# A change to a kernel

A Trainium2 kernel in raw Bass. Each change is traced through the code before it is run; then its result is given, and at the end why.

## The inputs

From the reference program:

~~~python
kernel_name = 'mk_gps_d1_gnn_r8_9af66a'
~~~

The reference program's inputs, by name, type and shape:

~~~text
x: float32 [12500, 256]
src: int32 [200000]
dst: int32 [200000]
edge_weight: float32 [200000]
L0_gnn_W_l: float32 [256, 256]
L0_gnn_b_l: float32 [256]
L0_gnn_W_r: float32 [256, 256]
L0_mix_Wq: float32 [256, 256]
L0_mix_Wk: float32 [256, 256]
L0_mix_Wv: float32 [256, 256]
L0_mix_Wm: float32 [256, 256]
L0_mix_W1: float32 [512, 512]
L0_mix_W2: float32 [512, 256]
L0_mix_g1: float32 [256]
L0_mix_b1: float32 [256]
L0_mix_g2: float32 [256]
L0_mix_b2: float32 [256]
L0_ffn_attention_mask: float32 [8, 1, 1, 512]
L0_ffn_wr: float32 [256, 1]
L0_ffn_br: float32 [1]
L0_ffn_w1: float32 [256, 1024]
L0_ffn_b1: float32 [1024]
L0_ffn_w2: float32 [1024, 256]
L0_ffn_b2: float32 [256]
~~~

## The kernel

This version passes the check below. Parts that the changes do not touch are left out, as marked.

~~~python
import numpy as np
import concourse.bass as bass
from concourse import mybir
from contextlib import ExitStack
f32 = mybir.dt.float32
f16 = mybir.dt.float16
f32r = mybir.dt.float32r
i32 = mybir.dt.int32
ALU = mybir.AluOpType
ACT = mybir.ActivationFunctionType
AX = mybir.AxisListType
P = 128
N, D, E = 12500, 256, 200000
NBLK = -(-N // P)
NPAD = NBLK * P
LASTROWS = N - (NBLK - 1) * P
NSUP = NBLK // 2
# ... lines 18 to 28 left out
PADNODE = NPAD - 1
# ... lines 30 to 32 left out
LN_EPS, ATT_EPS = 1e-5, 1e-6
HF = 4 * D
KK = max(1, N // 2) - 1
NSEL = -(-KK // P)
LASTSEL = KK - (NSEL - 1) * P
DIGIT = 4
HALFD = 16 // DIGIT
NDIG = 2 * HALFD
CAND = (1 << DIGIT) - 1
PCH = 14
NPCH = NBLK // PCH
CHALF = (NPCH - NPCH // 2, NPCH // 2)
FSTEPS = -(-NSEL // 2)
FSLOTS = 3
BPB = 7
LNS, LNT = 4, 3
# ... lines 49 to 58 stand in the diff
assert NSUP % GCH == 0 and 0 < LASTC < P and KG * 3 == RING and MG == RING and MFULL % 2 == 0
def past(i, k):
    return not isinstance(i, int) or i >= k
def steps(eng, body, n, unroll, tail=0):
    for i in range(min(unroll, n)):
        body(i, i, 0)
    end = (n - tail) // unroll
    if end > 1:
        with eng.Fori(1, end) as j:
            for s in range(unroll):
                body(j * unroll + s, s, j)
    for i in range(max(end, 1) * unroll, n):
        body(i, i % unroll, i // unroll)
def base_rows(i, done):
    n = done
    if i >= GCH + 4 and i % 6 != 5 and GCH * (done // GCH) + GCH + 4 <= i:
        n += 1
    return range(done, n)
def alone(eng, stood):
    eng.sem_inc(stood, 1)
class Chain:
    def __init__(self, eng, sem):
        self.eng, self.sem, self.base, self.n = eng, sem, 0, 0
    def at(self, base):
        self.base, self.n = base, 0
    def link(self, ins):
        self.n += 1
        ins.then_inc(self.sem, 1)
        self.eng.wait_ge(self.sem, self.base + self.n)
def build(nc, x, src, dst, W_l, b_l, W_r, Wq, Wk, Wv, Wm, W1, W2, g1, b1, g2, b2, wr, br, w1, fb1, w2, fb2, out):
    ds = bass.ds
    ctx = ExitStack()
    with ctx:
        def sb(name, shape, dt=f32):
            return ctx.enter_context(nc.sbuf_tensor(name, shape, dt))
        def sem(name):
            return ctx.enter_context(nc.semaphore(name))
        xtab = nc.dram_tensor("xtab", (NPAD, 2 * D), f16, kind="Internal").ap()
# ... lines 97 to 103 stand in the diff
            return t.rearrange("(b p) c -> p b c", p=P)[:, ds(i, n) if not isinstance(i, int) else slice(i, i + n), :]
        def turned(t, i):
            return t[ds(i, 1) if not isinstance(i, int) else slice(i, i + 1), :, :].rearrange("o p c -> p (o c)")
        def flat(v):
            return v.rearrange("p a b -> p (a b)")
        with nc.sbuf_tensor("agg", [P, NBLK, AGW], f32) as agg:
            pass
# ... lines 111 to 117 stand in the diff
        wq_s = sb("wq_s", [P, 2, D])
        wkv_s = sb("wkv_s", [P, 2, 2 * D])
        with nc.sbuf_tensor("lin_raw", [P, 2 * D + LRING * 4 * D], f32r) as lin_raw:
            pass
        wm_s = sb("wm_s", [P, 2, D])
        w1_s = sb("w1_s", [P, 4, 2 * D])
        w2_s = sb("w2_s", [P, 4, D])
        wlT = sb("wlT", [P, 2, D])
        wrT = sb("wrT", [P, 2, D])
        dstF = sb("dstF", [P, NG, TPG])
        srcI = sb("srcI", [P, NG, TPG], i32)
        rstd = sb("rstd", [P, NBLK])
        nmr = sb("nmr", [P, NBLK])
        res_s = sb("res_s", [P, NBLK])
        res_b = sb("res_b", [P, NBLK])
# ... lines 133 to 151 left out
        onehot = sb("onehot", [P, OHN, TPG, P], f16)
# ... lines 153 to 159 left out
        stats = sb("stats", [P, BPB, 6])
        mv = sb("mv", [P, BPB, 2])
        small = sb("small", [P, 64])
        work = sb("work", [P, 7184])
        edges_i = work[:, 0:2 * CH * GE].bitcast(i32).rearrange("p (a c e) -> p a c e", a=2, c=CH)
        edges_f = work[:, 0:2 * CH * GE].rearrange("p (a c e) -> p a c e", a=2, c=CH)
        wlr_n = work[:, 2 * CH * GE:2 * CH * GE + 4 * D].rearrange("p (a n) -> p a n", n=D)
# ... lines 167 to 185 left out
        ffw_in = sem("ffw_in")
# ... lines 187 to 200 left out
        ln_xn = sem("ln_xn")
# ... lines 202 to 204 left out
        ln_hi = sem("ln_hi")
        ln_lo = sem("ln_lo")
        ln_tab = sem("ln_tab")
        res_set = sem("res_set")
        ln_out = [sem(f"ln_out{i}") for i in range(LNT)]
        own_dve = sem("own_dve")
# ... lines 211 to 258 left out
        r_out = [sem(f"r_out{i}") for i in range(2)]
# ... lines 260 to 267 left out
        g_in = [sem(f"g_in{i}") for i in range(GRING)]
# ... lines 269 to 276 left out
        g_base = sem("g_base")
        base_first = sem("base_first")
        base_out = sem("base_out")
# ... lines 280 to 292 left out
        f_wh = sem("f_wh")
# ... lines 294 to 306 left out
        ln_x = [part(allsums, m * BPB * D, (BPB, D)) for m in range(NBATCH)]
        ln_t = [gath_raw[:, s * BPB * D:(s + 1) * BPB * D].bitcast(f16).rearrange("p (b c) -> p b c", c=2 * D)
                for s in range(LNT)]
        ln_ve, ln_rc = (small[:, a:a + BPB] for a in (32, 56))
# ... lines 311 to 313 left out
        kx = [part(work, 512 * s, (2, D)) for s in range(3)]
        kxn = part(work, 1536, (2, D))
        kxT = [part(work, 2048 + 512 * s, (2, SB)) for s in range(3)]
        kmin = part(work, 3584, (2, D))
        kk_s = part(work, 4096, (2, D))
        vaug = part(work, 4608, (2, 2, P + 1))
        qmin = part(work, 5136, (2, SB))
        qout = [part(work, 5648 + 512 * s, (2, SB)) for s in range(3)]
        mx = [part(work, 512 * s, (2, D)) for s in range(2)]
        mxT = [part(work, 1024 + 512 * s, (2, SB)) for s in range(2)]
        mq = [part(work, 2048 + 512 * s, (2, SB)) for s in range(2)]
        mmsgT = part(work, 3072, (2, SB))
        mynT = part(work, 3584, (2, SB))
        mmsg = myn = part(work, 4096, (2, D))
        mh1 = part(work, 4608, (4, SB))
        mr = [part(work, 5632 + 512 * s, (2, D)) for s in range(2)]
        gr = [part(work, 512 * s, (2, D)) for s in range(4)]
        glin = [part(lin_raw, 2 * D + 4 * D * s, (2, 2 * D)) for s in range(LRING)]
        gma = [part(work, 2048 + 512 * s, (2, D)) for s in range(2)]
        gaT = [part(work, 3072 + 512 * s, (2, SB)) for s in range(2)]
# ... lines 334 to 341 left out
        lin_h = [part(flat(wkv_s[:, :, :]), 512 * s, (2, D)).bitcast(f32r) for s in range(2)]
        lin_l = [wq_s[:, :, :], part(work, 6656, (2, D))]
        raw_i = work[0:1, 3584:3584 + 2 * NG].bitcast(i32)
        raw_f = work[0:1, 5648:5648 + 2 * NG].rearrange("o (g k) -> o g k", k=2)
        raw_c, raw_n = (work[0:1, a:a + NG - 1] for a in (6480, 5136))
        pool2 = agg[:, :, :].rearrange("p b c -> p (b c)")
        pool2r = split_raw[:, :, :].rearrange("p b c -> p (b c)")
        topk = dstF[:, :, :].rearrange("p g t -> p (g t)")
        s_tab = part(topk, 0, (HALFD, 16))[:, :, 0:CAND]
        s_unit = part(topk, 64, (HALFD, 16))[:, :, 0:CAND]
        s_cand, s_next, s_counts, s_got = (topk[:, a:a + CAND] for a in (128, 144, 160, 176))
        s_found, s_prefix, s_left, s_above = (topk[:, a:a + 1] for a in (192, 193, 194, 195))
        s_key, s_half = (topk[:, a:a + NBLK].bitcast(i32) for a in (300, 400))
        s_hi, s_low, s_over, s_keys = (topk[:, a:a + NBLK] for a in (500, 600, 700, 800))
        s_rk, s_rcol, s_rpos = (topk[:, a:a + NBLK].bitcast(i32) for a in (900, 1000, 1100))
        s_blk, s_lan = (topk[:, a:a + NSEL] for a in (1200, 1264))
        topk16 = srcI[:, :, :].rearrange("p g t -> p (g t)").bitcast(f16)
        iota16, tri16, ones16 = (topk16[:, a:a + P] for a in (0, 128, 256))
        col16, blk16 = topk16[:, 384:384 + NSEL], topk16[:, 448:448 + NBLK]
        s_eq, s_gt, s_sel, s_ties = (topk16[:, a:a + NBLK] for a in (576, 704, 832, 960))
# ... lines 362 to 370 stand in the diff
        f_xh = [part(pool2r, 5120 + 512 * k, (2, SB)) for k in range(FSLOTS)]
        f_xl = [part(pool2r, 14848 + 512 * k, (2, SB)) for k in range(FSLOTS)]
        fo = [part(pool2, 6656 + 512 * k, (2, D)) for k in range(FSLOTS)]
        fh = part(pool2, 8192, (HF // P, SB))
        f_junk = part(pool2, 10240, (2, D))
        fw1_s = part(pool2, 10752, (2, HF))
        fw2_s = part(pool2, 10752 + 2 * HF, (HF // P, D))
        fh_h = part(pool2r, 16384, (HF // P, SB))
        fw1_h = part(pool2r, 20480, (2, HF))
        fw2_h = part(pool2r, 20480 + 2 * HF, (HF // P, D))
        fh_l = part(pool2r, 8192, (HF // P, SB))
        fw1_l = part(pool2r, 10752, (2, HF))
        fw2_l = part(pool2r, 10752 + 2 * HF, (HF // P, D))
        def seg_values(eng, etype, g0, n):
            table = bnd[0:1, :, :].rearrange("o g k -> o (g k)")
            ap = table[0:1, 3 * g0:3 * g0 + 3 * n] if isinstance(g0, int) else table[0:1, ds(g0 * 3, 3 * n)]
            _, v = nc.values_load_multi_w_load_instructions(
                ap, engines=[etype], min_val=0, max_val=NBLK,
                skip_runtime_bounds_check_because="block numbers of node numbers below NPAD")
# ... lines 390 to 411 left out
                       (g2_s[:, :], g2.unsqueeze(0).to_broadcast([P, D])),
                       (b2_s[:, :], b2.unsqueeze(0).to_broadcast([P, D])),
                       (fb2_s[:, :], fb2.unsqueeze(0).to_broadcast([P, D])),
                       (wr_s[:, :], wr.rearrange("d o -> o d").to_broadcast([P, D])),
                       (br_s[:, :], br.unsqueeze(0).to_broadcast([P, 1])),
                       (g1_s[:, :], g1.rearrange("(c p) -> p c", p=P)),
                       (b1_s[:, :], b1.rearrange("(c p) -> p c", p=P)),
                       (fb1_s[:, :], fb1.rearrange("(c p) -> p c", p=P))]
        def bcast(v, n, w=D):
            return v.unsqueeze(1).to_broadcast([P, n, w])
        block = ctx.enter_context(nc.Block())
        @block.sync
        def _(e):
            def ln_load(m):
                e.dma_start(ln_x[m], rows(x, m * BPB, BPB)).then_inc(ln_x_in[m % LNS], 16)
# ... lines 427 to 432 stand in the diff
                e.dma_start(edges_i[:, a, 0:CH - 1, :],
                            t[0:(CH - 1) * P * GE].rearrange("(c p e) -> p c e", p=P, e=GE)).then_inc(edges_in, 16)
            e.wait_ge(edges_pad, 2)
            o = (CH - 1) * P * GE
            for a, t in ((0, src), (1, dst)):
                e.dma_start(edges_i[0:LASTC, a, CH - 1, :],
                            t[o:FULLG * GE].rearrange("(p e) -> p e", e=GE)).then_inc(edges_in, 16)
                e.dma_start(edges_i[LASTC:LASTC + 1, a, CH - 1, 0:RESTE],
                            t[FULLG * GE:E].rearrange("(p e) -> p e", p=1)).then_inc(edges_in, 16)
            ln_load(2)
            ln_load(3)
            e.dma_start(wlr_n[:, 0:2, :], W_l.rearrange("(c p) n -> p c n", p=P)).then_inc(wlr_in, 16)
            e.dma_start(wlr_n[:, 2:4, :], W_r.rearrange("(c p) n -> p c n", p=P)).then_inc(wlr_in, 16)
            for m in range(NBATCH):
# ... lines 447 to 453 stand in the diff
            e.wait_ge(tr_ps, 2 * CH + 2)
            for i in range(2):
                e.dma_start(kx[i], rows(x, 2 * i)).then_inc(k_x_in[i], 16)
            e.wait_ge(bnd_out, 16)
            e.dma_start(raw_i, bounds_d[0:NG, :].rearrange("(o g) k -> o (g k)", o=1)).then_inc(bnd_in, 16)
            with nc.allow_non_contiguous_dma("a few hundred biases"):
                for to, of in later_loads:
                    e.dma_start(to, of).then_inc(wts_in, 16)
            def k_io(i, s, j):
                if not (isinstance(i, int) and i >= NSUP - 2):
                    if past(i, 1):
                        e.wait_ge(k_xn, i)
                    e.dma_start(kx[(s + 2) % 3], rows(x, 2 * i + 4)).then_inc(k_x_in[(s + 2) % 3], 16)
                e.wait_ge(k_xnT, i + 1)
                e.dma_start(turned(xt_d, i), flat(kxT[s])).then_inc(xt_out[s], 16)
                e.wait_ge(k_Q, i + 1)
                e.dma_start(turned(q_d, i), flat(qout[s])).then_inc(q_out[s], 16)
# ... lines 471 to 475 left out
            def m_load(i, s):
                e.dma_start(mx[s], rows(x, 2 * i)).then_inc(m_x_in[s], 16)
                e.dma_start(flat(mq[s]), turned(q_d, i)).then_inc(m_q_in[s], 16)
            def m_load_xT(i, s):
                e.dma_start(flat(mxT[s]), turned(xt_d, i)).then_inc(m_xT_in[s], 16)
            m_load(0, 0)
            m_load_xT(0, 0)
            def l_store(i, s):
                e.wait_ge(l_lo, i + 1)
                to = turned(lin_d, i)
                e.dma_start(to[:, 0:2 * D], flat(lin_h[s].bitcast(f32))).then_inc(l_out[s], 16)
                e.dma_start(to[:, 2 * D:4 * D], flat(lin_l[s])).then_inc(l_out[s], 16)
            def m_io(i, s, j):
                if not (isinstance(i, int) and i == NSUP - 1):
                    if past(i, 1):
                        e.wait_ge(m_xs, i)
                        e.wait_ge(m_nd_ps, i)
# ... lines 493 to 499 stand in the diff
                    m_load_xT(i + 1, 1 - s)
                if past(i, 2):
# ... lines 502 to 511 stand in the diff
            for k in range(2):
                e.wait_ge(r_out[k], 16 * (GRING // 2))
            for i in range(GRING):
# ... lines 515 to 525 stand in the diff
                        e.wait_ge(r_out[k], 16 * len(range(k, NSUP, 2)))
# ... lines 527 to 540 stand in the diff
            e.dma_start(fw2_s, w2.rearrange("(k p) n -> p k n", p=P)).then_inc(ffw_in, 16)
            e.wait_ge(coef_set, 1)
            e.dma_start(coef_d.rearrange("(p b) k -> p (b k)", p=P), flat(gcoef)).then_inc(coef_out, 16)
            for s in range(FSLOTS):
                e.wait_ge(f_out[s], 32 * len(range(s, FSTEPS - 1, FSLOTS)) + (16 if (FSTEPS - 1) % FSLOTS == s else 0))
        @block.gpsimd
        def _(e):
            e.memset(edges_i[:, 0, CH - 1, :], 0).then_inc(edges_pad, 1)
            e.memset(edges_i[:, 1, CH - 1, :], PADNODE).then_inc(edges_pad, 1)
            e.memset(ones[:, :], 1.0).then_inc(cst, 1)
            e.memset(ident[:, :], 0.0).then_inc(cst, 1)
            e.wait_ge(cst, 2)
            e.affine_select(out=ident[:, :], in_=ident[:, :], compare_op=ALU.not_equal, fill=1.0,
                            base=0, pattern=[[-1, P]], channel_multiplier=1).then_inc(cst, 1)
            e.affine_select(out=tri[:, :], in_=ones[:, :], compare_op=ALU.is_gt, fill=0.0,
                            base=0, pattern=[[1, P]], channel_multiplier=-1).then_inc(cst, 1)
            hm = headm[:, :].rearrange("p (h d) -> p h d", d=DH)
            e.affine_select(out=hm, in_=ones[:, :].rearrange("p (h d) -> p h d", d=DH), compare_op=ALU.is_ge, fill=0.0,
                            base=0, pattern=[[-DH, P // DH], [0, DH]], channel_multiplier=1).then_inc(cst, 1)
            e.wait_ge(cst, 5)
            e.affine_select(out=hm, in_=hm, compare_op=ALU.is_ge, fill=0.0,
                            base=DH - 1, pattern=[[DH, P // DH], [0, DH]], channel_multiplier=-1).then_inc(cst, 1)
            e.affine_select(out=lastvalid[:, :], in_=ones[:, 0:1], compare_op=ALU.is_gt, fill=0.0,
                            base=LASTROWS, pattern=[[0, 1]], channel_multiplier=-1).then_inc(cst, 1)
            e.iota(iotaf[:, :], pattern=[[1, P]], base=0, channel_multiplier=0,
                   allow_small_or_imprecise_dtypes=True).then_inc(cst, 1)
            e.iota(blkbase[:, :], pattern=[[P, NBLK + 1]], base=0, channel_multiplier=0,
                   allow_small_or_imprecise_dtypes=True).then_inc(cst, 1)
            e.iota(pcol[:, :], pattern=[[0, 1]], base=0, channel_multiplier=1,
                   allow_small_or_imprecise_dtypes=True).then_inc(cst, 1)
            e.wait_ge(edges_in, 96)
# ... lines 572 to 578 stand in the diff
            ln_sent(e, NBATCH)
            e.memset(gath[:, :, 2 * D:2 * D + 1], 1.0).then_inc(ones_set, 1)
            for g in range(NG):
                s = g % RING
                if g >= RING:
                    e.wait_ge(grp_used, g - RING + 1)
                    alone(e, stood)
                for t in range(TPG):
                    if g * TPG + t >= NG * TPG - GPAD:
                        continue
                    e.indirect_dma_start(
                        out=gath[:, TPG * s + t, 0:2 * D], out_offset=None, in_=xtab[:, :],
                        in_offset=bass.IndirectOffsetOnAxis(ap=srcI[:, g, t:t + 1], axis=0)
                    ).then_inc(rows_in[s], 16)
            e.wait_ge(l_ps, NSUP)
# ... lines 594 to 596 left out
            for i in range(NSUP):
# ... lines 598 to 600 left out
                e.dma_start(flat(glin[i % LRING]), turned(lin_d, i)).then_inc(lin_in[i % LRING], 16)
            e.wait_ge(s_idx, 1)
            e.wait_ge(base_first, 16 * NFIRST)
            e.wait_ge(base_out, 16 * (NSUP - NFIRST))
# ... lines 605 to 637 left out
        def _(e):
# ... lines 639 to 643 left out
            e.reg_mov(full, 0)
            held, before, since = (e.alloc_register(f"dve_{n}") for n in ("held", "before", "since"))
            e.reg_mov(held, 0)
            e.reg_mov(since, 0)
            v.memset(nought[:, :], 0.0).then_inc(seg_done, OHN)
            def ln_stats(m):
                own.at(3 * m)
                e.wait_ge(ln_x_in[m % LNS], 16 * (m // LNS) + 16)
                for k in range(BPB):
                    last = v.bn_stats(stats[:, k, :], ln_x[m][:, k, :])
                own.link(last)
                alone(e, stood)
                for k in range(BPB):
                    last = v.bn_aggr(mv[:, k, :], stats[:, k, :])
                own.link(last)
# ... lines 659 to 664 stand in the diff
                                       op0=ALU.mult, op1=ALU.mult).then_inc(ln_tab, 1)
            def ln_low(m):
# ... lines 667 to 672 stand in the diff
                v.tensor_copy(dstF[:, c * P:c * P + n, :],
# ... lines 674 to 682 stand in the diff
            v.tensor_reduce(lo_hi[:, :, 1], edges_f[:, 1, :, :], AX.X, ALU.max).then_inc(bnd_found, 1)
            e.wait_ge(bnd_found, 2)
            v.tensor_copy(small_i[:, 0:2 * CH], small[:, 48:48 + 2 * CH]).then_inc(bnd_whole, 1)
            e.wait_ge(bnd_whole, 1)
            v.tensor_scalar(small_i[:, 0:2 * CH], small_i[:, 0:2 * CH], 7, None, ALU.arith_shift_right
                            ).then_inc(bnd_ready, 1)
            for c in range(CH):
                dst_chunk(c)
            e.wait_ge(tr_ps, 2 * CH + 2)
            v.tensor_copy(wlT[:, :, :], bank(0)).then_inc(tr_ev, 1)
            v.tensor_copy(wrT[:, :, :], bank(1)).then_inc(tr_ev, 1)
            e.wait_ge(ln_tab, NBATCH)
            v.tensor_scalar(res_s[:, :], rstd[:, :], 2.0, 1.0, ALU.mult, ALU.add).then_inc(res_set, 1)
            v.tensor_scalar(res_b[:, :], nmr[:, :], 2.0, None, ALU.mult).then_inc(res_set, 1)
            e.wait_ge(bnd_found, 2)
            v.memset(vaug[:, :, :, P:P + 1], 1.0).then_inc(k_ones, 1)
            e.wait_ge(cst, 10)
            e.wait_ge(agg_zero, NBATCH)
# ... lines 701 to 710 left out
            tab.link(v.scalar_tensor_tensor(out=raw_n, in0=hi[:, 0:NG - 1], scalar=1.0, in1=lo[:, 1:NG],
                                            op0=ALU.add, op1=ALU.subtract))
            tab.link(v.tensor_tensor(raw_n, raw_n, raw_c, ALU.mult))
            tab.link(v.tensor_tensor(bnd[:, 1:NG, 1], raw_n, lo[:, 1:NG], ALU.add))
            tab.link(v.scalar_tensor_tensor(out=raw_n, in0=hi[:, 0:NG - 1], scalar=float(NBLK), in1=raw_c,
                                            op0=ALU.subtract, op1=ALU.mult))
# ... lines 717 to 800 left out
            own_m = 3 * NBATCH
            def m_end(i, s, ch):
# ... lines 803 to 808 left out
                v.tensor_tensor(mr[s], h2, mr[s], ALU.add).then_inc(m_r, 1)
# ... lines 810 to 814 left out
            def l_low(i, s):
                e.wait_ge(l_hi, i + 1)
                v.tensor_tensor(lin_l[s].bitcast(f32r), lin_l[s], lin_h[s].bitcast(f32), ALU.subtract).then_inc(l_lo, 1)
# ... lines 818 to 857 left out
            last_two = [(i, own_m + 10 * NSUP - 10 + 5 * k) for k, i in enumerate((NSUP - 2, NSUP - 1))]
            for t, g in enumerate(tail):
# ... lines 860 to 883 left out
            for r in range(HALFD):
                step = float(1 << (16 - DIGIT * (r + 1)))
                v.tensor_scalar(s_tab[:, r, :], iotaf[:, 1:CAND + 1], step, None, ALU.mult)
# ... lines 887 to 890 left out
            v.tensor_scalar(col16, iotaf[:, 0:NSEL], -64.0, None, ALU.add)
            v.tensor_copy(blk16, iotaf[:, 0:NBLK]).then_inc(s_tab_set, 1)
            def g_sum(i):
                x = gx[i]
                e.wait_ge(g_in[i % GRING], 16 * (i // GRING) + 16)
                e.wait_ge(g_ps, i + 1)
                v.scalar_tensor_tensor(out=x, in0=bank(GP[i % GBANKS]), scalar=0.0, in1=gr[i % GRING],
# ... lines 898 to 934 left out
            own.link(v.tensor_scalar(small[:, 0:1], lastvalid[:, :], 1.0, 3.4e38, ALU.subtract, ALU.mult))
# ... lines 936 to 951 left out
            def search(keys, first):
                v.memset(s_prefix, 0.0)
                own.link(v.tensor_copy(s_cand, s_tab[:, 0, :]))
                for r in range(HALFD):
                    n = first + r
                    for h in range(2):
                        o, w = PCH * sum(CHALF[:h]), PCH * CHALF[h]
                        v.tensor_tensor(s_ge[:, o:o + w, :], keys[:, o:o + w].unsqueeze(2).to_broadcast([P, w, CAND]),
                                        bcast(s_cand, w, CAND), ALU.is_ge).then_inc(s_cnt, 1)
                    if r + 1 < HALFD:
                        v.tensor_scalar(s_next, s_tab[:, r + 1, :], s_prefix, None, ALU.add)
                    if n == 0:
                        coefficients()
                    e.wait_ge(s_tot, n + 1)
                    own.link(v.tensor_reduce(s_counts, part(ps[:, BA, :], 0, (PCH, CAND)).rearrange("p b k -> p k b"),
                                             AX.X, ALU.add))
                    own.link(v.tensor_scalar(s_got, s_counts, float(KK), None, ALU.is_ge, ALU.add,
                                             accum_out=s_found))
                    if r + 1 < HALFD:
                        own.link(v.scalar_tensor_tensor(out=s_cand, in0=s_unit[:, r, :], scalar=s_found, in1=s_next,
# ... lines 972 to 978 stand in the diff
            own.link(v.scalar_tensor_tensor(out=s_keys, in0=s_hi, scalar=s_prefix, in1=s_low,
                                            op0=ALU.is_equal, op1=ALU.mult))
            own.link(v.scalar_tensor_tensor(out=s_keys, in0=s_keys, scalar=-1.0, in1=s_over,
                                            op0=ALU.add, op1=ALU.add))
            search(s_keys, HALFD)
            v.tensor_scalar(s_gt, s_keys, s_prefix, None, ALU.is_gt, ALU.add, accum_out=s_above)
            v.tensor_scalar(s_eq, s_keys, s_prefix, None, ALU.is_equal).then_inc(s_cnt, 1)
            def ranked(n):
                e.wait_ge(s_tot, n)
                v.tensor_copy(s_held, ps[0:NBLK, BB, 0:P]).then_inc(s_cnt, 1)
                e.wait_ge(s_tot, n + 1)
            ranked(NDIG + 1)
            own.link(v.tensor_scalar(s_left, ps[:, BA, 0:1], -1.0, float(KK), ALU.mult, ALU.add))
            own.link(v.scalar_tensor_tensor(out=s_ties, in0=ps[:, BC, 0:NBLK], scalar=s_left, in1=s_eq,
                                            op0=ALU.is_lt, op1=ALU.mult))
            v.tensor_tensor(s_sel, s_ties, s_gt, ALU.add).then_inc(s_cnt, 1)
            ranked(NDIG + 3)
            own.link(v.scalar_tensor_tensor(out=s_rk, in0=s_sel, scalar=-8192.0, in1=ps[:, BC, 0:NBLK],
                                            op0=ALU.mult, op1=ALU.add))
            v.tensor_scalar(s_rcol, s_rk, 7, None, ALU.arith_shift_right)
# ... lines 999 to 1005 stand in the diff
                    e.wait_ge(s_mm, c - 1)
                v.tensor_tensor(s_is[k], bcast(col16, PCH, NSEL), s_col[:, b].unsqueeze(2).to_broadcast([P, PCH, NSEL]),
                                ALU.is_equal).then_inc(s_in_col, 1)
                v.tensor_tensor(s_oh[k], bcast(iota16, PCH, P), s_pos[:, b].unsqueeze(2).to_broadcast([P, PCH, P]),
                                ALU.is_equal)
                e.wait_ge(s_in_col, c + 1)
                v.tensor_tensor(s_pc[k][:, :, NSEL:2 * NSEL], s_is[k], blk16[:, b].unsqueeze(2).to_broadcast([P, PCH, NSEL]),
                                ALU.mult).then_inc(s_a, 1)
            e.wait_ge(s_mm, NPCH)
            own.link(v.tensor_scalar(s_blk, ps[:, BD, NSEL:2 * NSEL], float(P), None, ALU.mult))
            v.tensor_scalar(s_lan, ps[:, BD, 0:NSEL], float(NBLK), None, ALU.mult)
            own.link(v.tensor_tensor(sel_idx[:, :, 0], s_blk, ps[:, BD, 0:NSEL], ALU.add))
            v.tensor_tensor(sel_idx[:, :, 1], s_lan, ps[:, BD, NSEL:2 * NSEL], ALU.add).then_inc(s_idx, 1)
            e.wait_ge(f_wh, 2)
            v.tensor_tensor(fw1_l, fw1_s, fw1_h.bitcast(f32), ALU.subtract).then_inc(f_wl, 1)
            v.tensor_tensor(fw2_l, fw2_s, fw2_h.bitcast(f32), ALU.subtract).then_inc(f_wl, 1)
            def f_low_x(i, s):
                e.wait_ge(f_xT_h, i + 1)
                if past(i, FSLOTS):
                    e.wait_ge(f_h_ps, 4 * (i - FSLOTS + 1))
                v.tensor_tensor(f_xl[s], bank(BA), f_xh[s].bitcast(f32), ALU.subtract).then_inc(f_xT, 1)
            def f_norm(i, s, j):
                n = 1 if isinstance(i, int) and i == FSTEPS - 1 else 2
                e.wait_ge(f_in[s], 64 * j + 32 * n)
                for u in range(n):
                    last = v.tensor_scalar(frow[s][:, u, 0:D], frow[s][:, u, D:2 * D], fco[s][:, u, 0:1], fco[s][:, u, 1:2],
                                           ALU.subtract, ALU.mult)
# ... lines 1033 to 1035 left out
            def f_body(i, s, j):
# ... lines 1037 to 1039 left out
                for h in range(4):
                    e.wait_ge(f_hh, 4 * i + h + 1)
                    c = slice(2 * h, 2 * h + 2)
                    v.tensor_tensor(fh_l[:, c, :], fh[:, c, :], fh_h[:, c, :].bitcast(f32), ALU.subtract).then_inc(f_h, 1)
# ... lines 1044 to 1047 left out
                e.wait_ge(f_y_ps, i + 1)
                v.tensor_tensor(f_junk[:, 0:n, :], bank(BF)[:, 0:n, :], bcast(fb2_s[:, :], n), ALU.add).then_inc(f_yb, 1)
                e.wait_ge(f_yb, i + 1)
                if past(i, FSLOTS):
                    e.wait_ge(f_out[s], 32 * j)
                for u in range(n):
                    last = v.scalar_tensor_tensor(out=fo[s][:, u, :], in0=f_junk[:, u, :], scalar=fco[s][:, u, 2:3],
                                                  in1=frow[s][:, u, D:2 * D], op0=ALU.mult, op1=ALU.add)
                last.then_inc(f_o, 1)
            steps(e, f_body, FSTEPS, FSLOTS, 2)
        @block.scalar
        def _(e):
            a = nc.scalar
            own = Chain(e, own_act)
            def src_chunk(c):
                n = min(P, NG - c * P)
# ... lines 1064 to 1085 stand in the diff
            def xn_of(to, of, i, done):
                for u in range(2):
                    k = 2 * i + u
                    c = slice(k, k + 1) if isinstance(k, int) else ds(k, 1)
                    last = a.activation(to[:, u, :], of[:, u, :], ACT.Identity, bias=nmr[:, c], scale=rstd[:, c])
                last.then_inc(done, 1)
            e.wait_ge(ln_tab, NBATCH)
            e.wait_ge(k_x_in[0], 16)
            xn_of(kxn, kx[0], 0, k_xn)
            e.wait_ge(k_xT_ps, 1)
            a.activation(kxT[0], bank(BA), ACT.Copy).then_inc(k_xnT, 1)
            def k_body(i, s, j):
                more = not (isinstance(i, int) and i == NSUP - 1)
                s1 = (s + 1) % 3
                if more:
# ... lines 1101 to 1108 left out
                for u in range(2):
                    last = a.activation(vaug[:, u, :, 0:P], bank(BD)[:, u, :].rearrange("p (c n) -> p c n", c=2),
                                        ACT.Copy)
                if not more:
                    for c in range(2):
                        last = a.activation(vaug[:, 1, c, P:P + 1], lastvalid[:, :], ACT.Copy)
                last.then_inc(k_v, 1)
                if more:
# ... lines 1117 to 1120 left out
                    a.activation(kxT[s1], bank(BA), ACT.Copy).then_inc(k_xnT, 1)
# ... lines 1122 to 1130 left out
            def m_normed(to, of, k, base, done):
                own.at(base)
                own.link(a.activation(ln_f2[k], ln_c2[k], ACT.Sqrt))
                for u in range(2):
                    last = a.activation(ln_b2[k][:, u:u + 1], ln_ng[k][:, u:u + 1], ACT.Copy,
# ... lines 1136 to 1141 left out
            def l_high(i, s):
                e.wait_ge(l_ev, i + 1)
                a.activation(lin_h[s], lin_l[s], ACT.Copy).then_inc(l_hi, 1)
# ... lines 1145 to 1147 left out
            def m_body(i, s, j):
# ... lines 1149 to 1153 left out
                a.activation(mmsgT, bank(BB), ACT.Copy).then_inc(m_msgT, 1)
# ... lines 1155 to 1162 left out
                if past(i, 2):
                    e.wait_ge(r_out[s], 16 * j)
                for u in range(2):
                    k = 2 * i + u
                    c = slice(k, k + 1) if isinstance(k, int) else ds(k, 1)
                    last = a.activation(mr[s][:, u, :], mx[s][:, u, :], ACT.Identity, bias=res_b[:, c], scale=res_s[:, c])
# ... lines 1169 to 1174 left out
            a.activation(ident_r, ident[:, :], ACT.Copy).then_inc(g_id, 1)
            l_high(NSUP - 1, (NSUP - 1) % 2)
            m_norm2(NSUP - 1, 4 * NSUP - 2)
            def g_means(i, s):
                for u in range(2):
                    c = ds(2 * i + u, 1) if not isinstance(i, int) else slice(2 * i + u, 2 * i + u + 1)
                    last = a.activation(gma[s][:, u, :], agg[:, c, 0:D], ACT.Copy, scale=rcnt[:, c])
                last.then_inc(g_ma, 1)
            def g_turned(i, s):
# ... lines 1184 to 1186 left out
                a.activation(gaT[s], bank(G_T[s]), ACT.Copy).then_inc(g_aT, 1)
# ... lines 1188 to 1200 left out
            g_turned(0, 0)
            g_means(2, 0)
            g_turned(1, 1)
            made = 0
            for i in range(NSUP):
                if i + 2 < NSUP:
                    g_turned(i + 2, i % 2)
                if i + 3 < NSUP:
                    e.wait_ge(g_T_ps, i + 2)
                    g_means(i + 3, 1 - i % 2)
                if i % GCH == 1 and i > GCH:
                    g_root(i // GCH - 1)
                for p in base_rows(i, made):
                    g_out(p)
                    made += 1
# ... lines 1216 to 1229 stand in the diff
                    e.wait_ge(f_h_ps, 4 * (i - FSLOTS + 1))
                a.activation(f_xh[s], bank(BA), ACT.Copy).then_inc(f_xT_h, 1)
            f_copy(0, 0)
            def f_high(i, h):
                e.wait_ge(f_g, 4 * i + h + 1)
                a.activation(fh_h[:, 2 * h:2 * h + 2, :], fh[:, 2 * h:2 * h + 2, :], ACT.Copy).then_inc(f_hh, 1)
            def f_body(i, s, j):
                for h in range(4):
                    e.wait_ge(f_h_ps, 4 * i + h + 1)
                    if past(i, 1):
                        e.wait_ge(f_y_ps, i)
                    for c in (2 * h, 2 * h + 1):
                        last = a.activation(fh[:, c, :], bank(BB + h)[:, c % 2, :], ACT.Gelu_apprx_tanh,
                                            bias=fb1_s[:, c:c + 1])
                    last.then_inc(f_g, 1)
# ... lines 1245 to 1249 left out
        def _(e):
# ... lines 1251 to 1303 left out
            e.wait_ge(agg_zero, NBATCH)
# ... lines 1305 to 1417 left out
            for k, g in enumerate(tail):
# ... lines 1419 to 1431 left out
            def g_linear(i):
# ... lines 1433 to 1436 left out
                for k in range(2):
                    t.matmul(flat(to), ident_r, glin[i % LRING][:, k, :], start=k == 0, stop=False, skip_group_check=True)
# ... lines 1439 to 1454 left out
            for r in range(NDIG):
                for c in range(NPCH):
                    if c in (0, CHALF[0]):
                        e.wait_ge(s_cnt, 2 * r + 1 + (c > 0))
                    last = t.matmul(ps[:, BA, 0:PCH * CAND], ones16, flat(s_ge[:, c * PCH:(c + 1) * PCH, :]),
# ... lines 1460 to 1471 left out
            for c in range(NPCH):
                e.wait_ge(s_a, c + 1)
                e.wait_ge(s_lane, c + 1)
                for k in range(PCH):
                    last = t.matmul(ps[:, BD, 0:2 * NSEL], s_oh[c % 2][:, k, :], s_pc[c % 2][:, k, :],
                                    start=c == 0 and k == 0, stop=c == NPCH - 1 and k == PCH - 1, skip_group_check=True)
                last.then_inc(s_mm, 1)
            e.wait_ge(ffw_in, 32)
# ... lines 1480 to 1489 left out
            def split_products(to, left, right, start, stop):
                for k, (l, r) in enumerate(((0, 0), (0, 1), (1, 0))):
# ... lines 1492 to 1494 left out
            def f_body(i, s, j):
# ... lines 1496 to 1498 left out
                for o_ in range(HF // P):
                    if past(i, 1) and o_ % 2 == 0:
                        e.wait_ge(f_g, 4 * i - 3 + o_ // 2)
                    for c in range(2):
                        cols = slice(o_ * P, (o_ + 1) * P)
                        last = split_products(bank(BB + o_ // 2)[:, o_ % 2, :],
                                              [w[:, c, cols] for w in (fw1_h, fw1_l)],
# ... lines 1506 to 1513 left out
                for u in range(n):
                    for c in range(HF // P):
                        if u == 0 and c % 2 == 0:
                            e.wait_ge(f_h, 4 * i + c // 2 + 1)
                        last = split_products(bank(BF)[:, u, :], [h_[:, c, u * P:(u + 1) * P] for h_ in (fh_h, fh_l)],
                                              [w[:, c, :] for w in (fw2_h, fw2_l)], c == 0, c == HF // P - 1)
# ... lines 1520 to 1526 left out
def kernel(**inputs):
# ... lines 1528 to 1531 left out
    for name, key in _INS.items():
        a = np.ascontiguousarray(inputs[key])
        if name == "x":
            padded = np.zeros((NPAD, D), a.dtype)
# ... lines 1536 to 1538 left out
        args[name] = nc.dram_tensor(f"{name}_in", a.shape, mybir.dt.from_np(a.dtype), kind="ExternalInput").ap()
    args["out"] = nc.dram_tensor("out_rows", (NPAD, D), f32, kind="ExternalOutput").ap()
# ... lines 1541 to 1543 left out
~~~

## The check

Each version is built for the chip and then run in the instruction-level simulator with its race detector on. The run must end, and the outputs must be finite and agree with the reference within bounds. A version can fail by a data race, a semaphore race, a deadlock, NaN or inf, wrong values, a read of memory that it has not written, or a refusal by the build. The simulator fills memory that was never written with NaN and refuses most reads of bytes that still belong to an earlier tile.

## Change 1, to the kernel above

~~~diff
--- before.py
+++ after.py
@@ -49,10 +49,11 @@
 OHN = 4
 GPAD = (NG * GE - E) // P
 NBATCH = NBLK // BPB
+LASTCUT = ((0, 4), (4, BPB))
 GROW = 2 * D + 4
 GRING, GBANKS, LRING = 4, 4, 3
 GCH = 7
-NFIRST = 3
+NFIRST = 30
 GCOEF = 4
 AGW = D + 1
 assert NBLK % 2 == 0 and NSEL % 2 == 1 and NBLK % BPB == 0 and NBLK % PCH == 0 and NG * GE >= E and NG <= CH * P
@@ -97,7 +98,7 @@
         bounds_d = nc.dram_tensor("bounds_d", (CH * P, 2), i32, kind="Internal").ap()
         q_d = nc.dram_tensor("q_d", (NSUP, P, 2 * SB), f32, kind="Internal").ap()
         xt_d = nc.dram_tensor("xt_d", (NSUP, P, 2 * SB), f32, kind="Internal").ap()
-        r_d = nc.dram_tensor("r_d", (NPAD, D), f32, kind="Internal").ap()
+        r_d = nc.dram_tensor("r_d", (NSUP, P, 2 * D), f32, kind="Internal").ap()
         lin_d = nc.dram_tensor("lin_d", (NSUP, P, 4 * D), f32, kind="Internal").ap()
         coef_d = nc.dram_tensor("coef_d", (NPAD, GCOEF), f32, kind="Internal").ap()
         def rows(t, i, n=2):
@@ -111,7 +112,8 @@
         def ln_sent(eng, n):
             for k in range(LNT):
                 if len(range(k, n, LNT)):
-                    eng.wait_ge(ln_out[k], 16 * len(range(k, n, LNT)))
+                    twice = n == NBATCH and (n - 1) % LNT == k
+                    eng.wait_ge(ln_out[k], 16 * len(range(k, n, LNT)) + (16 * (len(LASTCUT) - 1) if twice else 0))
         split_raw = sb("split_raw", [P, NBLK, AGW], f32r)
         gath_raw = sb("gath_raw", [P, RING * TPG * GROW // 2])
         gath = gath_raw[:, :].bitcast(f16).rearrange("p (s c) -> p s c", c=GROW)
@@ -362,9 +364,9 @@
         s_col, s_pos = (topk16[:, a:a + NBLK] for a in (1088, 1216))
         s_held = topk16[0:NBLK, 1344:1344 + P]
         sel_idx = pool2[:, 1168:1168 + 2 * NSEL].bitcast(i32).rearrange("p (c k) -> p c k", k=2)
-        s_ge = pool2[:, 0:NBLK * CAND // 2].bitcast(f16).rearrange("p (b k) -> p b k", k=CAND)
-        s_oh, s_is, s_pc = ([pool2[:, a + w * k:a + w * k + PCH * m // 2].bitcast(f16).rearrange("p (b m) -> p b m", b=PCH)
-                             for k in range(2)] for a, w, m in ((15360, 1024, P), (17408, 512, NSEL), (18432, 1024, 2 * NSEL)))
+        s_ge = work[:, 6144:6144 + NBLK * CAND // 2].bitcast(f16).rearrange("p (b k) -> p b k", k=CAND)
+        s_oh, s_is, s_pc = ([work[:, a + w * k:a + w * k + PCH * m // 2].bitcast(f16).rearrange("p (b m) -> p b m", b=PCH)
+                             for k in range(2)] for a, w, m in ((0, 1024, P), (2048, 512, NSEL), (3072, 1024, 2 * NSEL)))
         fstg = [pool2[:, 1760 + 4 * k:1764 + 4 * k].bitcast(i32).rearrange("p (c k) -> p c k", k=2) for k in range(FSLOTS)]
         fco = [pool2[:, 1800 + 8 * k:1808 + 8 * k].rearrange("p (c k) -> p c k", k=GCOEF) for k in range(FSLOTS)]
         frow = [part(pool2, 2048 + 1024 * k, (2, 2 * D)) for k in range(FSLOTS)]
@@ -427,6 +429,10 @@
             def ln_store(m):
                 e.wait_ge(ln_lo, m + 1)
                 e.dma_start(rows(xtab, m * BPB, BPB), ln_t[m % LNT]).then_inc(ln_out[m % LNT], 16)
+            def ln_store_last(m):
+                for h, (a, z) in enumerate(LASTCUT):
+                    e.wait_ge(ln_lo, m + 1 + h)
+                    e.dma_start(rows(xtab, m * BPB + a, z - a), ln_t[m % LNT][:, a:z, :]).then_inc(ln_out[m % LNT], 16)
             ln_load(0)
             ln_load(1)
             for a, t in ((0, src), (1, dst)):
@@ -447,7 +453,9 @@
                 if m + LNS < NBATCH:
                     e.wait_ge(ln_ve_set, m + 1)
                     ln_load(m + LNS)
-                ln_store(m)
+                if m >= 1:
+                    ln_store(m - 1)
+            ln_store_last(NBATCH - 1)
             e.wait_ge(bnd_ready, 1)
             e.dma_start(bounds_d.rearrange("(c p) k -> p c k", p=P),
                         small_i[:, 0:2 * CH].rearrange("p (c k) -> p c k", k=2)).then_inc(bnd_out, 16)
@@ -493,7 +501,7 @@
                     m_load(i + 1, 1 - s)
                 if past(i, 2):
                     e.wait_ge(m_r, i - 1)
-                    e.dma_start(rows(r_d, 2 * i - 4), mr[s]).then_inc(r_out[s], 16)
+                    e.dma_start(turned(r_d, i - 2), flat(mr[s])).then_inc(r_out[s], 16)
                 if not (isinstance(i, int) and i == NSUP - 1):
                     if past(i, 1):
                         e.wait_ge(l_ps, i)
@@ -502,10 +510,10 @@
                     l_store(i - 2, s)
             steps(e, m_io, NSUP, 2)
             e.wait_ge(m_r, NSUP - 1)
-            e.dma_start(rows(r_d, 2 * NSUP - 4), mr[(NSUP - 2) % 2]).then_inc(r_out[(NSUP - 2) % 2], 16)
+            e.dma_start(turned(r_d, NSUP - 2), flat(mr[(NSUP - 2) % 2])).then_inc(r_out[(NSUP - 2) % 2], 16)
             def g_load(i):
                 s = i % GRING
-                e.dma_start(gr[s], rows(r_d, 2 * i)).then_inc(g_in[s], 16)
+                e.dma_start(flat(gr[s]), turned(r_d, i)).then_inc(g_in[s], 16)
             l_store(NSUP - 2, (NSUP - 2) % 2)
             e.wait_ge(l_ps, NSUP)
             e.wait_ge(m_xs, NSUP)
@@ -515,11 +523,10 @@
                 g_load(i)
             l_store(NSUP - 1, (NSUP - 1) % 2)
             e.wait_ge(m_r, NSUP)
-            e.dma_start(rows(r_d, 2 * NSUP - 2), mr[(NSUP - 1) % 2]).then_inc(r_out[(NSUP - 1) % 2], 16)
+            e.dma_start(turned(r_d, NSUP - 1), flat(mr[(NSUP - 1) % 2])).then_inc(r_out[(NSUP - 1) % 2], 16)
             def g_store(p):
                 e.wait_ge(g_base, p + 1)
                 e.dma_start(rows(out, 2 * p), gx[p]).then_inc(base_first if p < NFIRST else base_out, 16)
-            stored, made = 0, 0
             for i in range(NSUP):
                 if i + GRING == NSUP - 4:
                     for k in range(2):
@@ -527,14 +534,9 @@
                 if i + GRING < NSUP:
                     e.wait_ge(g_s, i + 1)
                     g_load(i + GRING)
-                for p in range(stored, made):
-                    g_store(p)
-                stored = made
-                made += len(base_rows(i, made))
-            for p in range(stored, NSUP):
+            for p in range(NSUP):
                 g_store(p)
             e.wait_ge(base_first, 16 * NFIRST)
-            e.wait_ge(base_out, 16 * (NSUP - NFIRST))
             e.wait_ge(g_ma, NSUP)
             e.wait_ge(g_T_ps, NSUP)
             e.dma_start(fw1_s, w1.rearrange("(k p) n -> p k n", p=P)).then_inc(ffw_in, 16)
@@ -572,7 +574,7 @@
             for a in range(2):
                 e.tensor_copy(edges_f[:, a, :, :], edges_i[:, a, :, :]).then_inc(edges_cast, 1)
             for m in range(NBATCH):
-                e.wait_ge(ln_lo, m + 1)
+                e.wait_ge(ln_lo, m + 1 if m < NBATCH - 1 else m + len(LASTCUT))
                 end = (m + 1) * BPB * D if m < NBATCH - 1 else NBLK * AGW
                 e.memset(allsums[:, m * BPB * D:end], 0.0).then_inc(agg_zero, 1)
             e.wait_ge(src_ev, CH)
@@ -659,6 +661,7 @@
                 own.link(v.tensor_scalar(ln_ve, mv[:, :, 1], LN_EPS, None, ALU.add))
                 e.sem_inc(ln_ve_set, 1)
                 v.reciprocal(ln_rc, ln_ve).then_inc(ln_var, 1)
+            def ln_shift(m):
                 e.wait_ge(ln_rstd, m + 1)
                 c = slice(m * BPB, (m + 1) * BPB)
                 v.scalar_tensor_tensor(out=nmr[:, c], in0=mv[:, :, 0], scalar=-1.0, in1=rstd[:, c],
@@ -667,6 +670,11 @@
                 e.wait_ge(ln_hi, m + 1)
                 t = ln_t[m % LNT]
                 v.tensor_tensor(t[:, :, D:2 * D], ln_x[m], t[:, :, 0:D], ALU.subtract).then_inc(ln_lo, 1)
+            def ln_low_last(m):
+                t = ln_t[m % LNT]
+                for h, (a, z) in enumerate(LASTCUT):
+                    e.wait_ge(ln_hi, m + 1 + h)
+                    v.tensor_tensor(t[:, a:z, D:2 * D], ln_x[m][:, a:z, :], t[:, a:z, 0:D], ALU.subtract).then_inc(ln_lo, 1)
             def dst_chunk(c):
                 n = min(P, NG - c * P)
                 e.wait_ge(tr_ps, CH + c + 1)
@@ -674,9 +682,11 @@
                               bank((CH + c) % 8, (TPG, P)).rearrange("p t g -> p g t")[:, 0:n, :]).then_inc(tr_ev, 1)
             for m in range(NBATCH):
                 ln_stats(m)
-                if m > 0:
-                    ln_low(m - 1)
-            ln_low(NBATCH - 1)
+                if m > 1:
+                    ln_low(m - 2)
+                ln_shift(m)
+            ln_low(NBATCH - 2)
+            ln_low_last(NBATCH - 1)
             lo_hi = small[:, 48:48 + 2 * CH].rearrange("p (c k) -> p c k", k=2)
             e.wait_ge(edges_cast, 2)
             v.tensor_reduce(lo_hi[:, :, 0], edges_f[:, 1, :, :], AX.X, ALU.min).then_inc(bnd_found, 1)
@@ -972,7 +982,6 @@
                                                         op0=ALU.mult, op1=ALU.add))
                     own.link(v.scalar_tensor_tensor(out=s_prefix, in0=s_unit[:, r, 0:1], scalar=s_found, in1=s_prefix,
                                                     op0=ALU.mult, op1=ALU.add))
-            e.wait_ge(base_first, 16 * NFIRST)
             search(s_hi, 0)
             v.tensor_scalar(s_over, s_hi, s_prefix, 65536.0, ALU.is_gt, ALU.mult)
             own.link(v.tensor_scalar(s_low, s_low, 1.0, None, ALU.add))
@@ -999,7 +1008,6 @@
             own.link(v.tensor_scalar(s_rpos, s_rk, P - 1, None, ALU.bitwise_and))
             v.tensor_copy(s_col, s_rcol)
             own.link(v.tensor_copy(s_pos, s_rpos))
-            e.wait_ge(base_out, 16 * (NSUP - NFIRST))
             for c in range(NPCH):
                 k, b = c % 2, slice(c * PCH, (c + 1) * PCH)
                 if c >= 2:
@@ -1064,22 +1072,33 @@
                 e.wait_ge(tr_ps, c + 1)
                 a.activation(srcI[:, c * P:c * P + n, :],
                              bank(c % 8, (TPG, P)).rearrange("p t g -> p g t")[:, 0:n, :], ACT.Copy).then_inc(src_ev, 1)
-            def ln_norm(m):
+            def ln_root(m):
                 e.wait_ge(ln_var, m + 1)
                 a.activation(rstd[:, m * BPB:m * BPB + BPB], ln_rc, ACT.Sqrt).then_inc(ln_rstd, 1)
-                e.wait_ge(ln_tab, m + 1)
-                for k in range(BPB):
+            def ln_norm(m, p, z):
+                for k in range(p, z):
                     c = slice(m * BPB + k, m * BPB + k + 1)
                     last = a.activation(ln_x[m][:, k, :], ln_x[m][:, k, :], ACT.Identity, bias=nmr[:, c], scale=rstd[:, c])
                 last.then_inc(ln_xn, 1)
-                e.wait_ge(ln_xn, m + 1)
+            def ln_high(m, p, z, n):
+                e.wait_ge(ln_xn, n)
+                a.activation(ln_t[m % LNT][:, p:z, 0:D], ln_x[m][:, p:z, :], ACT.Copy).then_inc(ln_hi, 1)
+            ln_root(0)
+            for m in range(NBATCH - 1):
+                e.wait_ge(ln_tab, m + 1)
+                ln_norm(m, 0, BPB)
+                ln_root(m + 1)
                 if m >= LNT:
                     e.wait_ge(ln_out[m % LNT], 16 * (m // LNT))
-                a.activation(ln_t[m % LNT][:, :, 0:D], ln_x[m], ACT.Copy).then_inc(ln_hi, 1)
-            for m in range(NBATCH):
-                ln_norm(m)
+                ln_high(m, 0, BPB, m + 1)
                 if 3 <= m < 3 + CH:
                     src_chunk(m - 3)
+            m = NBATCH - 1
+            e.wait_ge(ln_tab, m + 1)
+            e.wait_ge(ln_out[m % LNT], 16 * (m // LNT))
+            for h, (p, z) in enumerate(LASTCUT):
+                ln_norm(m, p, z)
+                ln_high(m, p, z, m + 1 + h)
             for to, of in key_loads:
                 e.dma_start(to, of).then_inc(wts_k, 16)
             e.wait_ge(tr_ps, 2 * CH + 2)
@@ -1216,14 +1235,15 @@
             g_root(NSUP // GCH - 1)
             for p in range(made, NSUP):
                 g_out(p)
-            e.wait_ge(ffw_in, 32)
-            a.activation(fw1_h, fw1_s, ACT.Copy).then_inc(f_wh, 1)
-            a.activation(fw2_h, fw2_s, ACT.Copy).then_inc(f_wh, 1)
             for c in range(NPCH):
                 e.wait_ge(s_in_col, c + 1)
                 if c >= 2:
                     e.wait_ge(s_mm, c - 1)
                 a.activation(s_pc[c % 2][:, :, 0:NSEL], s_is[c % 2], ACT.Copy, scale=pcol[:, 0:1]).then_inc(s_lane, 1)
+            e.wait_ge(ffw_in, 32)
+            e.wait_ge(base_out, 16 * (NSUP - NFIRST))
+            a.activation(fw1_h, fw1_s, ACT.Copy).then_inc(f_wh, 1)
+            a.activation(fw2_h, fw2_s, ACT.Copy).then_inc(f_wh, 1)
             def f_copy(i, s):
                 e.wait_ge(f_T_ps, i + 1)
                 if past(i, FSLOTS):
~~~

### Trace

1. Diff inventory.
- `LASTCUT = ((0, 4), (4, BPB))` is added; `NFIRST` goes from 3 to 30.
- `r_d` becomes (NSUP, P, 2D), stored and loaded through `turned`.
- `ln_sent` expects one more 16 on the last slot; `ln_store_last` cuts the last store in two.
- `s_ge`, `s_oh`, `s_is`, `s_pc` move from `pool2` to `work`.
- Sync stores batch m-1 after load m+4. All `g_store` calls come after the `g_load` loop, and its `base_out` wait goes.
- The gpsimd `ln_lo` count changes for m=13.
- Vector: `ln_stats` is split into stats and `ln_shift`, `ln_low` lags by two, and the last one is halved. Its waits on `base_first` and `base_out` are removed.
- Scalar: root, norm and high are reordered. The `s_lane` loop moves ahead of `ffw_in`, and a `base_out` wait is added before `fw1_h`.

2. Constants: NBLK=98, NSUP=49, NBATCH=14, NPCH=7, NSEL=49, CAND=15. LASTCUT covers blocks 0..3 and 4..6, with no gap.

3. Does the LN pipeline lock up? Vector runs stats(0), shift(0), which needs `ln_rstd` 1 from `ln_root(0)`. Scalar at m=0 waits `ln_tab` 1, norms, then does root(1), which needs `ln_var` 2 from stats(1). Vector reaches stats(1) with nothing pending. shift(1) needs `ln_rstd` 2, which is given before high(0). Then stats(2), and low(0) needs `ln_hi` 1. At m=3, scalar high(3) needs `ln_out[0]` 16 from store(0), issued at sync m=1 after `ln_lo` 1, which low(0) gave. At m=12, high needs `ln_out[0]` 64 from stores 0,3,6,9; low(9) ran at vector m=11. No cycle appears.

4. Loads: stats(4) needs load(4), issued at sync m=0. load(m+4) is issued before store(m-1), and store(m-1) waits for low(m-1), which follows stats(m+1). That batch was requested at sync m-3. It flows.

5. Last batch, m=13, slot 1. Scalar waits `ln_out[1]` at 64 (stores 1,4,7,10). `ln_xn` goes to 14 then 15, and `ln_high` waits n=14 and 15. `ln_hi` is 13+1, then 15; `ln_low_last` waits 14 and 15. `ln_lo` reaches 15, and sync waits 14, then 15. gpsimd waits 13+2=15 for m=13. `ln_out[1]` ends at 16*5+16=96; `ln_sent` computes 80+16. The counts match.

6. LN hazards. Could `ln_rc` be overwritten under scalar's Sqrt? stats(m+1) comes after shift(m), which waits `ln_rstd >= m+1`. `mv` is read by shift(m) before the next `bn_aggr` writes it, and that one stands behind the `own.link(last)` wait on the `bn_stats` of stats(m+1), which is issued after shift(m). The scalar norm of `rstd` follows `ln_tab`, itself behind `ln_rstd`. The hazards on `ln_rc` and `rstd` are closed by `e.wait_ge(ln_rstd, m + 1)`.

7. `r_d`: `turned(r_d, i-2)` gives [128, 512], and `flat(mr[s])` is [128, 512]. `g_load` reads the same layout back. The `r_out` waits stay at both places. The shapes agree.

8. Moved buffers. `s_ge` is work 6144..6879, overlapping `mr[1]` (6144..6656) and `lin_l[1]` (6656..7168). The `mr[1]` stores: before `g_load(45)`, sync waits the full `r_out` on both slots, and vector's `g_sum` waits `g_in` for those loads, so the reads are ordered. For `lin_l[1]`, the gpsimd wait before the `glin` load is in left-out lines; through `lin_in` and `g_ps` it would reach vector. `s_oh` (896 words each) lies in 0..1920 over `gr`, which vector itself consumed. `s_is` (343 each) is in 2048..2903 over `gma`, and `s_pc` (686 each) ends at 4782 over `gaT`. TensorE's reads of these precede `g_ps`. All end below 7184.

9. What did the vector waits on `base_first` and `base_out` protect? `agg` is entered and released, then `split_raw` of equal size is allocated, so `pool2` and `pool2r` appear to be the same bytes. The line defining `gx` is left out. Evidence for 512 words per step in `pool2`: the old waits stood before `s_ge` at `pool2` 0 (three stores, 0..1536) and before `s_oh` at 15360; 15360/512 = 30 is the new `NFIRST`. 49*512=25088 nearly fills the 25186 words. `fw1_s`/`fw2_s` at 10752..14848 are `gx[21]`..`gx[28]`, inside the 30.

10. Scalar writes `fw1_h` and `fw2_h` at 20480..24576, `gx[40]`..`gx[47]`. The added wait on `base_out` 16*19 covers steps 30..48. Sync's `base_first` 480 covers `fw1_s`. These two close.

11. What remains in `pool2` for vector before `s_idx`? `sel_idx = pool2[:, 1168:1168 + 2 * NSEL]`, words 1168..1266, was not moved. It falls in `gx[2]` (1024..1536). Sync's `g_store(2)` reads those bytes: `e.dma_start(rows(out, 2 * p), gx[p]).then_inc(base_first ...)`. Vector writes them in `own.link(v.tensor_tensor(sel_idx[:, :, 0], ...))`. The question is whether anything carries `base_first` to vector first.

12. Paths, one by one. Vector's own waits from the search on are `s_tot`, `s_in_col`, `s_mm` and its own chain. `s_tot` comes from TensorE, fed by `s_cnt` from vector. `s_mm` needs `s_a` (vector) and `s_lane` (scalar). Formerly the scalar loop stood behind `ffw_in` 32, issued by sync after both base waits; now it stands before `ffw_in`. TensorE's `ffw_in` wait comes after its `s_mm` loop. gpsimd waits `base_first` only after `s_idx`, which follows the write. Neither removed wait has a substitute in the printed lines. Scalar's new `base_out` wait follows `s_lane` and covers other rows.

13. Does `g_base` help? It shows scalar has produced the row before the store is issued; it says nothing of the DMA's read. Per the Trainium skill's DMA page, only the full completion increment gives an ordering. The store is now also issued later, after the whole `g_load` loop, on a queue independent of vector. TensorE's lines 1439-1454 and 1460-1471 and vector's 936-951 are left out; the verdict does not assume a base wait in them. `gcoef` is likewise unseen.

14. Remaining: the base stores wait on `g_base`, scalar emits all `g_out` before the `s_lane` loop, and vector's search needs neither, so no hang arises.

15. Weighing: LN counts, shapes and the moved buffers hold. The one fault is the vector write of `sel_idx` in `gx[2]` against the sync DMA reading `gx[2]`, unordered once both vector waits are gone and `s_lane` no longer sits behind `ffw_in`. The long search probably lets the store finish in time, so values would likely be right, but the race detector should report it. The residual doubt is the unseen placement of `gx`. Forecast: a data race.

Verdict before the run: it fails with a data race (chance of passing: 21 in 100).

### Result

The version failed with a data race.

~~~text
RaceCondition: Single-core race (core 0)
WRITE(agg) without proper synchronization with prior op READ(agg) that updates base_first to 48, but this WRITE only waited on base_first >= 0. The prior op is SDMA packets on HWDGE queue of SP (qSPDynamicHW) engines 0,1,2,3,4,5,6,7,8,9,10,11,12,13,14,15 (#543 on engine 0).
Prior Instruction I-462 :  SP DMACopy wait:S[g_base]>=3 out=[dt.float32@out_rows_set+131072:[[256, 128], [32768, 2], [1, 256]]] in=[dt.float32@agg_set+1028:[[25186, 128], [257, 2], [1, 256]]] queue=qSPDynamicHW mode=Copy oob_is_err=True cce_op=AluOpType.bypass single_packet=False ant_dge_precooked=True  update:S[base_first]+=16
Current Instruction I-16835 : DVE TensorTensor out=[dt.int32@agg_set+1168:[[25186, 128], [2, 49]]] in=[dt.float32@dstF_set+1200:[[1568, 128], [1, 49]], dt.float32@ps_set+1536:[[4096, 128], [1, 49]]] op=AluOpType.add  update:S[own_dve]++1
~~~

## Trying a fix

Steps 11 and 12 found it: I-16835 is the `sel_idx` write at `agg` 1168, I-462 is `g_store(2)` reading from 1028, raising `base_first` to 48. Vector needs that completion count; all 30 stores, 480, awaited just before the write, leaves the search free.

~~~diff
--- before.py
+++ after.py
@@ -1023,4 +1023,5 @@
             own.link(v.tensor_scalar(s_blk, ps[:, BD, NSEL:2 * NSEL], float(P), None, ALU.mult))
             v.tensor_scalar(s_lan, ps[:, BD, 0:NSEL], float(NBLK), None, ALU.mult)
+            e.wait_ge(base_first, 16 * NFIRST)
             own.link(v.tensor_tensor(sel_idx[:, :, 0], s_blk, ps[:, BD, 0:NSEL], ALU.add))
             v.tensor_tensor(sel_idx[:, :, 1], s_lan, ps[:, BD, NSEL:2 * NSEL], ALU.add).then_inc(s_idx, 1)
~~~

The wait at 480 counts every `base_first` increment, so both `sel_idx` writes follow the read of `gx[2]`. Scalar emits all `g_out` before its `s_lane` loop and sync needs nothing from `s_idx` for its base stores, so no deadlock should arise. Later writes over the rows stand behind `ffw_in` or `base_out`. Vector passed the search without a report, which speaks against a fault in the unseen `gcoef`. A fault after `s_idx` remains the risk. Chance of passing: 87 in 100.

The patched version passed the check.

The pass confirms that waiting for 480 before `sel_idx` cures the fault; the patched version was not run on a chip. It gives up the overlap of this write with stores 3 to 29, which do not touch its words but share `base_first`. The forecast's "Later writes over the rows stand behind `ffw_in` or `base_out`" is inexact: SP's load of `fw1_s` stands behind SP's own `base_first` wait and raises `ffw_in`.

## Why change 1 failed

The deciding rule, from the Trainium skill's DMA page, is that only the full completion increment shows that a DMA has finished; `g_base` shows only that the source was ready. Before the change, vector's wait for all three first stores, 48, stood before `search(s_hi, 0)` and protected the write. A chip has no order here either: a late store could send index integers to `out`. How often was not measured.

The trace in hindsight. Steps 11 and 12 decided it. The layout in step 9 was a guess, since the `gx` line is left out. Its "512 words per step" is false: the message gives 514, two blocks of 257. So its "three stores, 0..1536" should be 0 to 1540, its match "15360/512 = 30" is a coincidence (word 15360 lies in `gx[29]`), and 49 steps of 514 fill the 25186 words exactly.

Step 9's "`gx[21]`..`gx[28]`" should be `gx[20]` to `gx[28]`. Step 10's "`gx[40]`..`gx[47]`" should be `gx[39]` to `gx[47]`. Step 11's "`gx[2]` (1024..1536)" should be 1028 to 1540. The overlap and the cover of the waits survive these corrections.

Step 8's "over `gaT`" holds for `s_pc[0]` only: `s_pc[1]`, 4096 to 4781, lies over `mmsg` and `mh1`. The trace did not check that overlap, and the passing run reported nothing there. Step 8 rested partly on unseen lines for `lin_l[1]`. The failing run settles the doubt in step 15 about the placement of `gx` and the one in step 13 about a hidden `base_first` wait. The patched version passed with a wait on `base_first` put back, later in the code than the old one and at the new count.

To carry over. When buffers move out of a region and the waits guarding it are deleted, list every remaining write into that region and find a completion wait for each DMA read it overlaps, either the writer's own or one that reaches it through another engine. Include the indirect order lost when another engine's loop moves ahead of its wait.
